# Slot counts of the value tiles and the shared scratch tiles in the fused two-layer graph kernel

A Trainium2 kernel in Tile, reviewed for correctness before it was run.

## The reference

~~~python
import numpy as np
import jax
import jax.numpy as jnp
def _softmax(x, axis=-1):
    return jax.nn.softmax(x, axis=axis)
def _gelu(x):
    return jax.nn.gelu(x, approximate=True)
def _silu(x):
    return jax.nn.silu(x)
def _sigmoid(x):
    return jax.nn.sigmoid(x)
def _layernorm(x, axis=-1, eps=1e-5):
    m = jnp.mean(x, axis=axis, keepdims=True)
    v = jnp.var(x, axis=axis, keepdims=True)
    return (x - m) / jnp.sqrt(v + eps)
def _scatter_add(tgt, idx, src, axis=0):
    return tgt.at[idx].add(src)
def _segment_sum(src, seg, n):
    return jax.ops.segment_sum(src, seg, n)
kernel_name = 'mk_adj_resnorm_d2_adj_512_56dca3'
def setup_inputs(seed: int = 0):
    np.random.seed(seed)
    _w = jnp.asarray
    def _rec_inputs():
        import jax
        import jax.numpy as jnp
        _gk = jax.random.key(seed)
        x = -0.0003929 + 0.9999 * jax.random.normal(jax.random.fold_in(_gk, 1), (64, 256, 512), jnp.float32)
        _a = jax.random.bernoulli(jax.random.fold_in(_gk, 2), 0.03125, (64, 256, 256))
        _a = jnp.logical_or(_a, jnp.swapaxes(_a, -1, -2))
        _a = jnp.logical_or(_a, jnp.eye(256, dtype=bool))
        _af = _a.astype(jnp.float32)
        _af = _af * jax.random.uniform(jax.random.fold_in(_gk, 3), (64, 256, 256), jnp.float32, 0.05, 1)
        adj = _af
        return x, adj
    x, adj = _rec_inputs()
    def _L0_gnn_setup():
        import jax, jax.numpy as jnp
        import numpy as np
        EPS = 1e-06
        key = jax.random.key(seed)
        k1, k2, k3 = jax.random.split(key, 3)
        B, N, F, O = (8, 4096, 512, 512)
        x = jax.random.normal(k1, (B, N, F), dtype=jnp.float32)
        adj = jax.random.uniform(k2, (B, N, N), dtype=jnp.float32)
        W = jax.random.normal(k3, (O, 2 * F), dtype=jnp.float32) * (1.0 / np.sqrt(2 * F))
        return {'x': x, 'adj': adj, 'W': W}
    _L0_gnn_all = _L0_gnn_setup()
    _L0_gnn_in = {k: v for k, v in _L0_gnn_all.items() if k in ('W', )}
    del _L0_gnn_all
    def _L1_gnn_setup():
        import jax, jax.numpy as jnp
        import numpy as np
        EMBED_DIM = 512
        NUM_HEADS = 8
        HEAD_DIM = EMBED_DIM // NUM_HEADS
        SCALE = HEAD_DIM ** (-0.5)
        B, S = (16, 1024)
        key = jax.random.key(seed)
        ks = jax.random.split(key, 12)
        init = lambda k, shape: jax.random.normal(k, shape, dtype=jnp.float32) * EMBED_DIM ** (-0.5)
        return {'x': jax.random.normal(ks[0], (B, S, EMBED_DIM), dtype=jnp.float32), 'adj_matrix': jax.random.uniform(ks[1], (B, S, S), dtype=jnp.float32), 'bond_matrix': jax.random.uniform(ks[2], (B, S, S), dtype=jnp.float32), 'Wq': init(ks[3], (EMBED_DIM, EMBED_DIM)), 'bq': jnp.zeros((EMBED_DIM,), jnp.float32), 'Wk': init(ks[4], (EMBED_DIM, EMBED_DIM)), 'bk': jnp.zeros((EMBED_DIM,), jnp.float32), 'Wv': init(ks[5], (EMBED_DIM, EMBED_DIM)), 'bv': jnp.zeros((EMBED_DIM,), jnp.float32), 'Wo': init(ks[6], (EMBED_DIM, EMBED_DIM)), 'bo': jnp.zeros((EMBED_DIM,), jnp.float32), 'seq_len': S}
    _L1_gnn_all = _L1_gnn_setup()
    _L1_gnn_in = {k: v for k, v in _L1_gnn_all.items() if k in ('Wq', 'bq', 'Wk', 'bk', 'Wv', 'bv', 'Wo', 'bo', )}
    del _L1_gnn_all
    return {
        "x": x,
        "adj": adj,
        "L0_gnn_W": _L0_gnn_in["W"],
        "L1_gnn_Wq": _L1_gnn_in["Wq"],
        "L1_gnn_bq": _L1_gnn_in["bq"],
        "L1_gnn_Wk": _L1_gnn_in["Wk"],
        "L1_gnn_bk": _L1_gnn_in["bk"],
        "L1_gnn_Wv": _L1_gnn_in["Wv"],
        "L1_gnn_bv": _L1_gnn_in["bv"],
        "L1_gnn_Wo": _L1_gnn_in["Wo"],
        "L1_gnn_bo": _L1_gnn_in["bo"],
    }
def reference(x, adj, L0_gnn_W, L1_gnn_Wq, L1_gnn_bq, L1_gnn_Wk, L1_gnn_bk, L1_gnn_Wv, L1_gnn_bv, L1_gnn_Wo, L1_gnn_bo):
    import jax
    import jax.numpy as jnp
    def _L0_gnn_ref(x, adj, W):
        import jax, jax.numpy as jnp
        import numpy as np
        EPS = 1e-06
        deg = jnp.sum(adj, axis=-1, keepdims=True)
        agg = jnp.einsum('bij,bjf->bif', adj, x) / jnp.maximum(deg, EPS)
        cat = jnp.concatenate([x, agg], axis=2)
        out = jnp.einsum('bnf,of->bno', cat, W)
        return jax.nn.relu(out)
    def _L1_gnn_ref(x, adj_matrix, bond_matrix, Wq, bq, Wk, bk, Wv, bv, Wo, bo, seq_len):
        import jax, jax.numpy as jnp
        import numpy as np
        EMBED_DIM = 512
        NUM_HEADS = 8
        HEAD_DIM = EMBED_DIM // NUM_HEADS
        SCALE = HEAD_DIM ** (-0.5)
        B, S = (16, 1024)
        b = x.shape[0]
        def proj(W, bias):
            y = jnp.einsum('bse,fe->bsf', x, W) + bias
            return y.reshape(b, seq_len, NUM_HEADS, HEAD_DIM).transpose(0, 2, 1, 3)
        q, k, v = (proj(Wq, bq), proj(Wk, bk), proj(Wv, bv))
        scores = jnp.einsum('bhqd,bhkd->bhqk', q, k) * SCALE
        mask = (adj_matrix + bond_matrix)[:, None, :, :]
        scores = scores * mask
        attn = jax.nn.softmax(scores, axis=-1)
        ctx = jnp.einsum('bhqk,bhkd->bhqd', attn, v)
        ctx = ctx.transpose(0, 2, 1, 3).reshape(b, seq_len, EMBED_DIM)
        return jnp.einsum('bse,fe->bsf', ctx, Wo) + bo
    x = _layernorm(x + _L0_gnn_ref(x, adj, L0_gnn_W), axis=-1)
    x = _layernorm(x + _L1_gnn_ref(x, adj, adj, L1_gnn_Wq, L1_gnn_bq, L1_gnn_Wk, L1_gnn_bk, L1_gnn_Wv, L1_gnn_bv, L1_gnn_Wo, L1_gnn_bo, 256), axis=-1)
    return x
~~~

## The kernel before

This version deadlocked:

~~~text
DeadlockException: Deadlock detected!
Tile x_4_1107 (needed by I-1108, InstDMACopy from kernel.py::66) is waiting for a slot of tag 'x' of pool 'sb' (bufs=4); all of that tag's slots are held by x_0_117, x_1_284, x_2_396, x_3_680.
Tile xT_4_1223 (needed by I-1224, InstStreamTranspose from kernel.py::209) is waiting for a slot of tag 'xT' of pool 'sb' (bufs=1); all of that tag's slots are held by xT_3_796.
Tile v_1_836 (needed by I-911, InstTensorTensor from kernel.py::332) is waiting for a slot of tag 'v' of pool 'sb' (bufs=1); all of that tag's slots are held by v_0_479.
Tile adj_5_1218 (needed by I-1219, InstDMACopy from kernel.py::66) is waiting for a slot of tag 'adj' of pool 'sb' (bufs=4); all of that tag's slots are held by adj_1_221, adj_2_333, adj_3_445, adj_4_791.
Tile x1T_2_775 (needed by I-783, InstStreamTranspose from kernel.py::146) is waiting for a slot of tag 'x1T' of pool 'sb' (bufs=1); all of that tag's slots are held by x1T_1_429.
If the tiles on a line above must be live at the same time, raise bufs= for their tag or give some of them another tag.
  line 479, in kernel: with tile.TileContext(nc) as tc:
~~~

~~~python
from contextlib import ExitStack
import concourse.bass as bass
import concourse.tile as tile
from concourse import mybir
from concourse._compat import with_exitstack
F32 = mybir.dt.float32
AF = mybir.ActivationFunctionType
ALU = mybir.AluOpType
AX = mybir.AxisListType
P = 128
LN_EPS = 1e-5
DEG_EPS = 1e-6
@with_exitstack
def kernel_body(
    ctx: ExitStack,
    tc: tile.TileContext,
    x: bass.AP,
    adj: bass.AP,
    w0t: bass.AP,
    wqt: bass.AP,
    bq: bass.AP,
    wkt: bass.AP,
    bk: bass.AP,
    wvt: bass.AP,
    bv: bass.AP,
    wot: bass.AP,
    bo: bass.AP,
    out: bass.AP,
):
    nc = tc.nc
    B, N, F = x.shape
    H = 8
    D = F // H
    NT = N // P
    FC = F // P
    G = F // 2
    L = 32
    A = P // L
    QSCALE = 2.0 * D ** -0.5
    const = ctx.enter_context(tc.tile_pool(name="const", bufs=1))
    sb = ctx.enter_context(tc.tile_pool(name="sb", bufs=1))
    small = ctx.enter_context(tc.tile_pool(name="small", bufs=6))
    bounce = ctx.enter_context(tc.tile_pool(name="bounce", bufs=2, space=bass.MemoryType.DRAM))
    banks = ctx.enter_context(tc.tile_pool(name="banks", bufs=8, space=bass.MemoryType.PSUM))
    def bank(name):
        return banks.tile([P, F], F32, tag="ps", name=name)
    def token_rows(tile, dram, a):
        rows = dram.rearrange("(a t l) f -> a l t f", a=A, t=NT)
        return tile[a * L : (a + 1) * L], rows[a]
    xs, adjs, zxs = {}, {}, {}
    def load_turned(b):
        if b >= B:
            return
        zxs[b] = sb.tile([P, A, NT, F // A], F32, tag="z", name=f"z_x_{b}", bufs=3)
        for a in range(A):
            nc.sync.dma_start(
                out=zxs[b][a * L : (a + 1) * L].rearrange("m b t k -> m (b t) k"),
                in_=x[b, :, a * P : (a + 1) * P].rearrange("(g m) k -> m g k", m=L),
            )
    def load_rows(tiles, dram, b, tag):
        if b >= B:
            return
        tiles[b] = sb.tile([P, NT, dram.shape[2]], F32, tag=tag, name=f"{tag}_{b}", bufs=4)
        for a in range(A):
            dst, src = token_rows(tiles[b], dram[b], a)
            nc.sync.dma_start(out=dst, in_=src)
    neg_half = const.tile([P, 1], F32, name="neg_half")
    nc.gpsimd.memset(neg_half, -0.5)
    B11, B21, B22, T1, T2, T3, T4 = range(7)
    w0 = const.tile([P, 7, 2, 2, G], F32, name="w0")
    wqk = const.tile([P, 7, 2, 2, G], F32, name="wqk")
    wv = const.tile([P, 7, 2, G], F32, name="wv")
    wo = const.tile([P, 7, 2, G], F32, name="wo")
    def load_blocks(queue, dst, dram, swapped=False, natural=False):
        for blk, kh, nh in ((B11, 0, 0), (T3, 0, 1), (B21, 1, 0), (B22, 1, 1)):
            nh ^= swapped
            cols = dram[:, nh * G : (nh + 1) * G]
            if natural:
                rows = cols.rearrange("(c p) o -> p c o", p=P)
                queue.dma_start(out=dst(slice(None), blk), in_=rows[:, 2 * kh : 2 * kh + 2])
                continue
            rows = cols.rearrange("(a c l) o -> a l c o", a=A, c=FC)
            for a in range(A):
                queue.dma_start(
                    out=dst(slice(a * L, (a + 1) * L), blk), in_=rows[a, :, 2 * kh : 2 * kh + 2]
                )
    def sum_blocks(engine, w):
        for dst, a, b in ((T1, T3, B11), (T2, B22, T1), (T3, B22, T3), (T4, B21, T2)):
            engine.tensor_tensor(w[:, dst], w[:, a], w[:, b], ALU.subtract)
    load_turned(0)
    load_blocks(nc.scalar, lambda p, k: w0[p, k, :, 1], w0t[F:])
    load_blocks(nc.scalar, lambda p, k: w0[p, k, :, 0], w0t[:F])
    load_rows(adjs, adj, 0, "adj")
    load_rows(xs, x, 0, "x")
    load_blocks(nc.scalar, lambda p, k: wqk[p, k, :, 0], wqt, swapped=True)
    load_blocks(nc.scalar, lambda p, k: wqk[p, k, :, 1], wkt, swapped=True)
    load_blocks(nc.scalar, lambda p, k: wv[p, k], wvt)
    load_blocks(nc.scalar, lambda p, k: wo[p, k], wot, natural=True)
    bqk = const.tile([P, 2, FC], F32, name="bqk")
    nc.scalar.dma_start(out=bqk[:, 0], in_=bq)
    nc.scalar.dma_start(out=bqk[:, 1], in_=bk)
    bvT = const.tile([P, FC], F32, name="bvT")
    nc.scalar.dma_start(out=bvT, in_=bv.rearrange("o (c p) -> p (o c)", p=P))
    bo_sb = const.tile([P, F], F32, name="bo_sb")
    nc.scalar.dma_start(out=bo_sb, in_=bo.to_broadcast([P, F]))
    sum_blocks(nc.vector, w0.rearrange("p k c m o -> p k (c m o)"))
    nc.vector.tensor_scalar(bqk[:, 0], bqk[:, 0], QSCALE, None, ALU.mult)
    for k in (B11, T3, B21, B22):
        nc.vector.tensor_scalar(wqk[:, k, :, 0], wqk[:, k, :, 0], QSCALE, None, ALU.mult)
    sum_blocks(nc.vector, wqk.rearrange("p k c m o -> p k (c m o)"))
    sum_blocks(nc.gpsimd, wv.rearrange("p k c o -> p k (c o)"))
    bv_all = sb.tile([P, FC, P], F32, tag="h", name="bv_all", bufs=4)
    nc.vector.tensor_copy(bv_all, bvT.unsqueeze(2).to_broadcast([P, FC, P]))
    ps = bank("p_bv")
    for n, blocks in enumerate(((B11, B21), (T3, B22))):
        for c in range(FC):
            nc.tensor.matmul(
                ps[:, n * G : (n + 1) * G],
                lhsT=bv_all[:, c],
                rhs=wo[:, blocks[c // 2], c % 2],
                start=(c == 0),
                stop=(c == FC - 1),
            )
    nc.vector.tensor_tensor(bo_sb, ps, bo_sb, ALU.add)
    sum_blocks(nc.gpsimd, wo.rearrange("p k c o -> p k (c o)"))
    def layer_norm(dst, src, tag):
        stats = small.tile([P, 6], F32, tag="stats", name=f"stats_{tag}")
        nc.vector.bn_stats(stats, src)
        mv = small.tile([P, 2], F32, tag="mv", name=f"mv_{tag}")
        nc.vector.bn_aggr(mv, stats)
        ve = small.tile([P, 1], F32, tag="ve", name=f"ve_{tag}")
        nc.gpsimd.tensor_scalar(ve, mv[:, 1:2], LN_EPS, None, ALU.add)
        rstd = small.tile([P, 1], F32, tag="rstd", name=f"rstd_{tag}")
        nc.gpsimd.tensor_tensor(rstd, ve, neg_half, ALU.pow)
        nc.vector.tensor_scalar(dst, src, mv[:, 0:1], rstd, ALU.subtract, ALU.mult)
    def transposed(dst, src, tag):
        C = dst.shape[1]
        way = bounce.tile([NT * A, L, A * C * L], F32, tag=f"way{C}", name=f"way_{tag}")
        nc.sync.dma_start(out=way.rearrange("(t b) m k -> (b m) t k", t=NT), in_=src)
        z = sb.tile([P, NT, A, C * L], F32, tag="z", name=f"z_{tag}", bufs=3)
        for a in range(A):
            nc.sync.dma_start(
                out=z[a * L : (a + 1) * L].rearrange("m t b k -> m (t b) k"),
                in_=way[:, :, a * C * L : (a + 1) * C * L].rearrange("g m k -> m g k"),
            )
        nc.vector.transpose(
            dst.rearrange("p c t (b m) -> p (t b) c m", m=L),
            z.rearrange("p t b (c l) -> p (t b) c l", l=L),
        )
    def transposed_s(dst, src, tag):
        _, _, C, R, _ = dst.shape
        z = sb.tile([P, A, C, R, L], F32, tag="z", name=f"z_{tag}", bufs=3)
        nc.vector.transpose(
            z.rearrange("p a c r l -> p r (a c) l"), src.rearrange("p r (k l) -> p r k l", l=L)
        )
        way = bounce.tile([A, L, A, C * R * L], F32, tag="way_s", name=f"way_{tag}", bufs=4)
        nc.sync.dma_start(
            out=way.rearrange("b l a k -> (b l) (a k)"), in_=z.rearrange("p a c r l -> p (a c r l)")
        )
        for a in range(A):
            nc.sync.dma_start(
                out=dst[a * L : (a + 1) * L].rearrange("l b c r m -> l b (c r m)"),
                in_=way[:, :, a].rearrange("b l k -> l b k"),
            )
    def token_sums(src, tag):
        def block(t, kh):
            return src[:, 2 * kh : 2 * kh + 2, t]
        sums = sb.tile([P, 4, 2, P], F32, tag="sums", name=f"sums_{tag}", bufs=2)
        s1, s2, s3, s4 = (sums[:, k] for k in range(4))
        nc.gpsimd.tensor_tensor(s1, block(1, 0), block(1, 1), ALU.add)
        nc.gpsimd.tensor_tensor(s2, s1, block(0, 0), ALU.subtract)
        nc.gpsimd.tensor_tensor(s3, block(0, 0), block(1, 0), ALU.subtract)
        nc.gpsimd.tensor_tensor(s4, block(0, 1), s2, ALU.subtract)
        return {1: block(0, 0), 2: block(0, 1), 3: s4, 4: block(1, 1), 5: s1, 6: s2, 7: s3}
    WEIGHTS = {1: B11, 2: B21, 3: B22, 4: T4, 5: T1, 6: T2, 7: T3}
    def winograd(multiply, keep, join, last, psums):
        pa, pb, pc = psums
        multiply(5, pc, True)
        m5 = keep(5, pc, 1, 1)
        yield
        multiply(1, pa, True)
        m1 = keep(1, pa, 0, 0)
        yield
        multiply(3, pc, False)
        yield
        multiply(6, pa, False)
        u2 = keep(2, pa, 0, 1)
        yield
        join(0, 1, pc, u2)
        multiply(2, pb, True)
        join(0, 0, pb, m1)
        yield
        multiply(7, pa, False)
        join(1, 1, pa, m5)
        yield
        multiply(4, pa, False)
        last(pa)
        yield
    def together(*works):
        works = [w for w in works if w is not None]
        while works:
            works = [w for w in works if next(w, works) is not works]
    xTs, aTs, x1Ts, qks, vs, sTs, cTs = {}, {}, {}, {}, {}, {}, {}
    xSs, x1Ss, cSs = {}, {}, {}
    def prepare(b):
        xT = sb.tile([P, FC, NT, P], F32, tag="xT", name=f"xT_{b}")
        z = zxs.pop(b)
        for t in range(NT):
            nc.vector.transpose(
                xT[:, :, t].rearrange("p c (b m) -> p b c m", m=L),
                z[:, :, t].rearrange("p b (c l) -> p b c l", l=L),
            )
        xSs[b] = token_sums(xT, f"x_{b}")
        deg = small.tile([P, NT], F32, tag="deg", name=f"deg_{b}")
        nc.vector.tensor_reduce(deg, adjs[b], AX.X, ALU.add)
        nc.vector.tensor_scalar(deg, deg, DEG_EPS, None, ALU.max)
        rdeg = small.tile([P, NT], F32, tag="rdeg", name=f"rdeg_{b}")
        nc.vector.reciprocal(rdeg, deg)
        an = sb.tile([P, NT, N], F32, tag="h", name=f"an_{b}", bufs=4)
        for t in range(NT):
            nc.vector.tensor_scalar(an[:, t], adjs[b][:, t], rdeg[:, t : t + 1], None, ALU.mult)
        aTs[b] = sb.tile([P, NT, NT, P], F32, tag="aT", name=f"aT_{b}")
        transposed(aTs[b], an, f"a_{b}")
    def kept(k, b, what, shape):
        big = len(shape) > 2
        return sb.tile(shape, F32, tag=f"m{k}_{'big' if big else 'small'}", name=f"m{k}_{what}_{b}")
    oys = {}
    def project0(b):
        left = xSs.pop(b)
        oy = sb.tile([P, 2, NT, F], F32, tag="oy", name=f"oy_{b}")
        oys[b] = oy
        pc, pa, pb = (bank(f"p0{s}_{b}").rearrange("p (m o) -> p m o", m=2) for s in "cab")
        def multiply(k, ps, start):
            for c in range(2):
                nc.tensor.matmul(
                    ps,
                    lhsT=left[k][:, c],
                    rhs=w0[:, WEIGHTS[k], c],
                    start=start and c == 0,
                    stop=True,
                    skip_group_check=True,
                )
        def keep(k, ps, t, n):
            m = kept(k, b, "0", [P, 2, G])
            nc.scalar.copy(m, ps)
            return m
        def part(t, n):
            return oy[:, :, t, n * G : (n + 1) * G]
        def join(t, n, ps, m):
            nc.vector.tensor_tensor(part(t, n), ps, m, ALU.add)
        def last(ps):
            nc.scalar.copy(part(1, 0), ps)
        return winograd(multiply, keep, join, last, (pa, pb, pc))
    def layer0(b):
        aT, oy, x1 = aTs.pop(b), oys.pop(b), xs[b]
        for t in range(NT):
            ps = bank(f"pm_{b}_{t}")
            for j in range(NT):
                nc.tensor.matmul(
                    ps, lhsT=aT[:, j, t], rhs=oy[:, 1, j], start=(j == 0), stop=(j == NT - 1)
                )
            h = oy[:, 0, t]
            nc.vector.tensor_tensor(h, ps, h, ALU.add)
            nc.vector.scalar_tensor_tensor(h, h, 0.0, x1[:, t], ALU.max, ALU.add)
            layer_norm(x1[:, t], h, f"0_{b}_{t}")
        x1T = sb.tile([P, FC, NT, P], F32, tag="x1T", name=f"x1T_{b}")
        transposed(x1T, x1, f"x1_{b}")
        for t in range(NT):
            nc.gpsimd.tensor_tensor(x1[:, t], x1[:, t], bo_sb, ALU.add)
        x1Ss[b] = token_sums(x1T, f"x1_{b}")
    def queries_keys(b):
        left = x1Ss[b]
        qk = sb.tile([P, 2, FC, N], F32, tag="qk", name=f"qk_{b}")
        qks[b] = qk
        pc, pa, pb = (bank(f"pq{s}_{b}").rearrange("p (m j q) -> p m j q", m=2, j=2) for s in "cab")
        def multiply(k, ps, start):
            for m in range(2):
                for j in range(2):
                    for c in range(2):
                        nc.tensor.matmul(
                            ps[:, m, j],
                            lhsT=wqk[:, WEIGHTS[k], c, m, j * P : (j + 1) * P],
                            rhs=left[k][:, c],
                            start=start and m == j == c == 0,
                            stop=True,
                            skip_group_check=True,
                        )
        def biased(dst, ps, n):
            for m in range(2):
                for j in range(2):
                    c = 2 * (1 - n) + j
                    nc.scalar.activation(
                        dst[:, m, j], ps[:, m, j], AF.Identity, bias=bqk[:, m, c : c + 1]
                    )
        def keep(k, ps, t, n):
            m = kept(k, b, "q", [P, 2, G]).rearrange("p m (j q) -> p m j q", j=2)
            biased(m, ps, n)
            return m
        def part(t, n):
            return qk[:, :, 2 * (1 - n) : 2 * (1 - n) + 2, t * P : (t + 1) * P]
        def join(t, n, ps, m):
            nc.vector.tensor_tensor(part(t, n), ps, m, ALU.add)
        def last(ps):
            biased(part(1, 0), ps, 0)
        return winograd(multiply, keep, join, last, (pa, pb, pc))
    def thirds(what, b):
        pc, pa, pb = (bank(f"{what}{s}_{b}")[:, :G] for s in "cab")
        return pa, pb, pc
    def right_weights(left, w):
        def multiply(k, ps, start):
            for c in range(2):
                nc.tensor.matmul(
                    ps,
                    lhsT=left[k][:, c],
                    rhs=w[:, WEIGHTS[k], c],
                    start=start and c == 0,
                    stop=True,
                    skip_group_check=True,
                )
        return multiply
    def values(b):
        left = x1Ss.pop(b)
        v = sb.tile([P, NT, F], F32, tag="v", name=f"v_{b}")
        vs[b] = v
        def keep(k, ps, t, n):
            m = kept(k, b, "v", [P, G])
            nc.scalar.copy(m, ps)
            return m
        def part(t, n):
            return v[:, t, n * G : (n + 1) * G]
        def join(t, n, ps, m):
            nc.vector.tensor_tensor(part(t, n), ps, m, ALU.add)
        def last(ps):
            nc.scalar.copy(part(1, 0), ps)
        return winograd(right_weights(left, wv), keep, join, last, thirds("pv", b))
    def attend(b, hps):
        qk, aj = qks[b], adjs[b]
        scs = {(hp, j): bank(f"sc_{b}_{hp}_{j}").rearrange("p (t k) -> p t k", t=NT) for hp in hps for j in range(2)}
        for hp in hps:
            for t in range(NT):
                for j in range(2):
                    d = slice(j * D, (j + 1) * D)
                    nc.tensor.matmul(
                        scs[hp, j][:, t],
                        lhsT=qk[d, 0, hp, t * P : (t + 1) * P],
                        rhs=qk[d, 1, hp].rearrange("d (t b m) -> d b t m", t=NT, m=L),
                        start=True,
                        stop=True,
                    )
        for hp in hps:
            s = sb.tile([P, 2, NT, N], F32, tag="s", name=f"s_{b}_{hp}", bufs=3)
            for j in range(2):
                nc.vector.tensor_tensor(s[:, j], scs[hp, j], aj, ALU.mult)
            nmax = small.tile([P, 2, NT], F32, tag="nmax", name=f"nmax_{b}_{hp}")
            nc.vector.tensor_reduce(nmax, s, AX.X, ALU.max, negate=True)
            total = small.tile([P, 2, NT], F32, tag="total", name=f"total_{b}_{hp}")
            for j in range(2):
                for t in range(NT):
                    nc.scalar.activation(
                        s[:, j, t],
                        s[:, j, t],
                        AF.Exp,
                        bias=nmax[:, j, t : t + 1],
                        accum_out=total[:, j, t : t + 1],
                    )
            rtotal = small.tile([P, 2, NT], F32, tag="rtotal", name=f"rtotal_{b}_{hp}")
            nc.vector.reciprocal(rtotal, total)
            for j in range(2):
                for t in range(NT):
                    nc.vector.tensor_scalar(
                        s[:, j, t], s[:, j, t], rtotal[:, j, t : t + 1], None, ALU.mult
                    )
            sTs[b, hp] = sb.tile([P, A, NT, 2 * NT, L], F32, tag="sT", name=f"sT_{b}_{hp}", bufs=3)
            transposed_s(sTs[b, hp], s.rearrange("p j t k -> p (j t) k"), f"s_{b}_{hp}")
    def context(b, hps):
        if b not in cTs:
            cTs[b] = sb.tile([P, FC, NT, P], F32, tag="ctxT", name=f"ctxT_{b}")
        ps = bank(f"pc_{b}_{hps[0]}").rearrange("p (n q) -> p n q", n=len(hps))
        for n, hp in enumerate(hps):
            sT = sTs.pop((b, hp))
            for c in range(NT):
                for j in range(2):
                    h = 2 * hp + j
                    nc.tensor.matmul(
                        ps[j * D : (j + 1) * D, n],
                        lhsT=vs[b][:, c, h * D : (h + 1) * D],
                        rhs=sT[:, :, c, j * NT : (j + 1) * NT].rearrange("p b t m -> p t b m"),
                        start=(c == 0),
                        stop=(c == NT - 1),
                    )
        nc.scalar.copy(
            cTs[b][:, hps[0] : hps[-1] + 1].rearrange("p n t q -> p n (t q)"), ps
        )
        if hps[-1] == FC - 1:
            cSs[b] = token_sums(cTs[b], f"c_{b}")
    hs = {}
    def project1(b):
        cTs.pop(b)
        left, x1 = cSs.pop(b), xs[b]
        hs[b] = [sb.tile([P, F], F32, tag="h", name=f"h1_{b}_{t}", bufs=4) for t in range(NT)]
        def rest(t, n):
            return x1[:, t, n * G : (n + 1) * G]
        def part(t, n):
            return hs[b][t][:, n * G : (n + 1) * G]
        def keep(k, ps, t, n):
            m = kept(k, b, "o", [P, G])
            nc.vector.tensor_tensor(m, ps, rest(t, n), ALU.add)
            return m
        def join(t, n, ps, m):
            nc.vector.tensor_tensor(part(t, n), ps, m, ALU.add)
        def last(ps):
            nc.vector.tensor_tensor(part(1, 0), ps, rest(1, 0), ALU.add)
        return winograd(right_weights(left, wo), keep, join, last, thirds("po", b))
    def finish(b):
        xs.pop(b)
        for t, h in enumerate(hs.pop(b)):
            layer_norm(h, h, f"1_{b}_{t}")
            for a in range(A):
                rows = out[b].rearrange("(a t l) f -> a t l f", a=A, t=NT)
                nc.sync.dma_start(out=rows[a, t], in_=h[a * L : (a + 1) * L])
    FIRST, SECOND = (0, 1), (2, 3)
    def iteration(i):
        if i + 4 > 0:
            load_turned(i + 4)
        if 0 <= i < B:
            attend(i, FIRST)
        two, end = 0 <= i + 2 < B, 0 <= i - 1 < B
        together(project0(i + 2) if two else None, project1(i - 1) if end else None)
        if end:
            finish(i - 1)
        if i + 3 > 0:
            load_rows(xs, x, i + 3, "x")
        if 0 <= i < B:
            attend(i, SECOND)
            adjs.pop(i)
        if two:
            layer0(i + 2)
        if i + 4 > 0:
            load_rows(adjs, adj, i + 4, "adj")
        if 0 <= i + 3 < B:
            prepare(i + 3)
        if 0 <= i < B:
            context(i, FIRST)
        if 0 <= i + 1 < B:
            together(queries_keys(i + 1), values(i + 1))
        if 0 <= i < B:
            context(i, SECOND)
    with tc.manual_schedule(engines={mybir.EngineType.PE}):
        for i in range(-3, B + 1):
            iteration(i)
def kernel(
    x, adj, L0_gnn_W, L1_gnn_Wq, L1_gnn_bq, L1_gnn_Wk, L1_gnn_bk, L1_gnn_Wv, L1_gnn_bv, L1_gnn_Wo, L1_gnn_bo
):
    import numpy as np
    import concourse.bacc as bacc
    from concourse.bass_utils import run_bass_kernel_spmd
    given = {
        "x": x,
        "adj": adj,
        "w0t": np.asarray(L0_gnn_W).T,
        "wqt": np.asarray(L1_gnn_Wq).T,
        "bq": np.asarray(L1_gnn_bq).reshape(-1, P).T,
        "wkt": np.asarray(L1_gnn_Wk).T,
        "bk": np.asarray(L1_gnn_bk).reshape(-1, P).T,
        "wvt": np.asarray(L1_gnn_Wv).T,
        "bv": np.asarray(L1_gnn_bv).reshape(1, -1),
        "wot": np.asarray(L1_gnn_Wo).T,
        "bo": np.asarray(L1_gnn_bo).reshape(1, -1),
    }
    nc = bacc.Bacc("TRN2", target_bir_lowering=False, num_devices=1)
    arrays, args = {}, []
    for name, a in given.items():
        a = np.ascontiguousarray(a)
        arrays[f"in_{name}_dram"] = a
        args.append(
            nc.dram_tensor(f"in_{name}_dram", a.shape, mybir.dt.from_np(a.dtype), kind="ExternalInput").ap()
        )
    out = nc.dram_tensor("out_dram", x.shape, F32, kind="ExternalOutput").ap()
    with tile.TileContext(nc) as tc:
        kernel_body(tc, *args, out)
    r = run_bass_kernel_spmd(nc, [arrays], core_ids=[0])
    return r.results[0]["out_dram"]
~~~

## The change

The previous build deadlocked because `v_{b+1}` had to be written while `v_b` was still waiting for its second half of context matmuls. The change gives tag `v` two slots, so `values(i + 1)` can run before `context(i, SECOND)` in the fixed TensorE order. To pay for part of that SBUF, tag `h`, shared by `bv_all`, `an` and the final row tiles, goes from four slots to three. The arithmetic of the kernel is meant to stay the same.

~~~diff
--- before.py
+++ after.py
@@ -108,9 +108,9 @@
     for k in (B11, T3, B21, B22):
         nc.vector.tensor_scalar(wqk[:, k, :, 0], wqk[:, k, :, 0], QSCALE, None, ALU.mult)
     sum_blocks(nc.vector, wqk.rearrange("p k c m o -> p k (c m o)"))
     sum_blocks(nc.gpsimd, wv.rearrange("p k c o -> p k (c o)"))
-    bv_all = sb.tile([P, FC, P], F32, tag="h", name="bv_all", bufs=4)
+    bv_all = sb.tile([P, FC, P], F32, tag="h", name="bv_all", bufs=3)
     nc.vector.tensor_copy(bv_all, bvT.unsqueeze(2).to_broadcast([P, FC, P]))
     ps = bank("p_bv")
     for n, blocks in enumerate(((B11, B21), (T3, B22))):
         for c in range(FC):
@@ -215,9 +215,9 @@
         nc.vector.tensor_reduce(deg, adjs[b], AX.X, ALU.add)
         nc.vector.tensor_scalar(deg, deg, DEG_EPS, None, ALU.max)
         rdeg = small.tile([P, NT], F32, tag="rdeg", name=f"rdeg_{b}")
         nc.vector.reciprocal(rdeg, deg)
-        an = sb.tile([P, NT, N], F32, tag="h", name=f"an_{b}", bufs=4)
+        an = sb.tile([P, NT, N], F32, tag="h", name=f"an_{b}", bufs=3)
         for t in range(NT):
             nc.vector.tensor_scalar(an[:, t], adjs[b][:, t], rdeg[:, t : t + 1], None, ALU.mult)
         aTs[b] = sb.tile([P, NT, NT, P], F32, tag="aT", name=f"aT_{b}")
         transposed(aTs[b], an, f"a_{b}")
@@ -319,9 +319,9 @@
                 )
         return multiply
     def values(b):
         left = x1Ss.pop(b)
-        v = sb.tile([P, NT, F], F32, tag="v", name=f"v_{b}")
+        v = sb.tile([P, NT, F], F32, tag="v", name=f"v_{b}", bufs=2)
         vs[b] = v
         def keep(k, ps, t, n):
             m = kept(k, b, "v", [P, G])
             nc.scalar.copy(m, ps)
@@ -396,9 +396,9 @@
     hs = {}
     def project1(b):
         cTs.pop(b)
         left, x1 = cSs.pop(b), xs[b]
-        hs[b] = [sb.tile([P, F], F32, tag="h", name=f"h1_{b}_{t}", bufs=4) for t in range(NT)]
+        hs[b] = [sb.tile([P, F], F32, tag="h", name=f"h1_{b}_{t}", bufs=3) for t in range(NT)]
         def rest(t, n):
             return x1[:, t, n * G : (n + 1) * G]
         def part(t, n):
             return hs[b][t][:, n * G : (n + 1) * G]
~~~

## The check

The check is the build for the chip, then a run in the instruction-level simulator with its race detector on. The run must end, and the outputs must be finite and agree with the reference within bounds. The ways it can end:

A. it passes
B. a data race: two accesses to the same memory (SBUF, PSUM or DRAM) that nothing orders, a PSUM bank conflict among them
C. a semaphore race: a wait that different increments can meet, or an increment or clear that is not ordered with a wait and can change what the wait sees
D. deadlock or hang: instructions wait on each other for ever, whether the build finds the cycle, the simulator stops, or the run times out
E. NaN or inf turns up in an output or on the way
F. wrong values: finite, but they differ from the reference by more than the check allows
G. a read of memory that was never written or still holds another tile's data, or an access out of bounds
H. the build refuses the kernel: no space, an operand or instruction that the hardware rules do not allow, or a check of the builder such as low-precision accumulation
I. the chip stops the program with an error

## The review, before the run

**The reported cycle.** TensorE keeps program order under `tc.manual_schedule`. In `values(1)`, `multiply(4, pa, False)` must wait for `join(1, 1, pa, m5)`, which writes `v_1`. With one slot, `v_1` waited for `context(0, SECOND)`, which comes later on TensorE. With two slots, `v_1` takes the free one, and `v_2` reuses `v_0` after iteration 0. This cycle is closed.

**Tag `h` with three slots.** First writes run `an_{i+2}`, `h1_{i-1}_0`, `h1_{i-1}_1`, `an_{i+3}`. Each `an` is freed by its DMA into `way`, and each `h1` pair by the stores in `finish`. Three slots suffice. All three call sites agree on `bufs=3`.

**SBUF space, per partition.**
- `const`: `w0` 28 KiB, `wqk` 28, `wv` 14, `wo` 14, `bo_sb` 2. That is 86 KiB, plus three tiny tiles.
- `sb`, first part: z 12, x 16, adj 8, h 6, sums 8, xT 4, aT 2, m-big 6, m-small 3 KiB.
- `sb`, second part: oy 8, x1T 4, qk 8, v 8, s 12, sT 12, ctxT 4 KiB. The `sb` total is 121 KiB, against 119 before.
- `small`: nine tags with six slots each. Every tile is padded to 32 B, so this is 1728 B. The three tiny `const` tiles add 96 B.

The total is 207 KiB + 1824 B = 213,792 B. The Trainium skill's SBUF page gives 224 KiB active less 16 KiB of DMA scratch, about 208 KiB or 212,992 B. The new layout is about 800 B over.

The old layout, 2 KiB smaller, fitted with about 1.2 KiB to spare. Dropping one `h` slot returns 2 KiB while the second `v` slot costs 4 KiB. Without padding the tiny tiles take under 0.7 KiB and the sum would just fit, so the verdict rests on that padding. All pools stay open for the whole body, so nothing overlaps.

**Tag `sums`, `bufs=2`, untouched.** At the start of iteration 1 three of its tiles must be live:
- `sums_x1_2`, read until `queries_keys(2)`/`values(2)` near the end of that iteration;
- `sums_x_3`, read by `project0(3)` up to `multiply(7, …)`;
- `sums_c_0`, needed by the first multiply of `project1(0)`.

`together(project0(...), project1(...))` issues `project1`'s `multiply(5, …)` in round one, before `project0`'s `multiply(7, …)` in round six. First writes go `sums_x1_2`, `sums_x_3`, `sums_c_0`, so the last finds both slots held and TensorE stops. If the space check passes, this is a new slot deadlock, and `v` no longer hides it.

**Other tags checked.**
- `sT` (3 slots): the fourth tile waits for `context(i, FIRST)`, which does not depend on it. Safe.
- `x1T` (1 slot): its write waits for `values(i + 1)`. It holds one `z` slot meanwhile, but the `z_s` tiles needed by `context(i, …)` come earlier in order. Safe.
- `qk` and `aT`: the previous tile's readers precede the next write. Safe.
- PSUM: six banks for queries, keys and values plus one for context, out of eight. Safe.

**Accumulation.** Reused banks start with `start=True` on the first matmul. In the `winograd` products, later groups use `start=False` either to add deliberately or to overwrite columns whose bits are clear. The change does not touch this.

**Races, values, uninitialised reads.** Tile generates the ordering, and the change alters no operand, shape or index.

The place that deserves least trust is the SBUF total, with the `sums` slots next. Space should be refused when pools are placed, before scheduling can find the `sums` cycle.

A 2%, B 1%, C 0%, D 39%, E 0%, F 2%, G 1%, H 55%, I 0%.

Forecast: H.

## The result

The version was refused by the build.

~~~text
ValueError: Not enough space for pool "small" with 1.6875 kb per partition, max_allocated=0 in MemoryType.SB. There was 0.75 kb per partition left
  Pool allocated at kernel.py:42
  line 480, in kernel: kernel_body(tc, *args, out)
~~~

## The repair

A later version passed the same check. Against the failing version:

~~~diff
--- before.py
+++ after.py
@@ -165,7 +165,7 @@
     def token_sums(src, tag):
         def block(t, kh):
             return src[:, 2 * kh : 2 * kh + 2, t]
-        sums = sb.tile([P, 4, 2, P], F32, tag="sums", name=f"sums_{tag}", bufs=2)
+        sums = sb.tile([P, 4, 2, P], F32, tag="sums", name=f"sums_{tag}", bufs=3)
         s1, s2, s3, s4 = (sums[:, k] for k in range(4))
         nc.gpsimd.tensor_tensor(s1, block(1, 0), block(1, 1), ALU.add)
         nc.gpsimd.tensor_tensor(s2, s1, block(0, 0), ALU.subtract)
@@ -173,28 +173,30 @@
         nc.gpsimd.tensor_tensor(s4, block(0, 1), s2, ALU.subtract)
         return {1: block(0, 0), 2: block(0, 1), 3: s4, 4: block(1, 1), 5: s1, 6: s2, 7: s3}
     WEIGHTS = {1: B11, 2: B21, 3: B22, 4: T4, 5: T1, 6: T2, 7: T3}
-    def winograd(multiply, keep, join, last, psums):
+    def winograd(multiply, keep, part, psums):
         pa, pb, pc = psums
+        def join(ps, t, n):
+            nc.vector.tensor_tensor(part(t, n), ps, part(t, n), ALU.add)
         multiply(5, pc, True)
-        m5 = keep(5, pc, 1, 1)
+        keep(pc, 1, 1)
         yield
         multiply(1, pa, True)
-        m1 = keep(1, pa, 0, 0)
+        keep(pa, 0, 0)
         yield
         multiply(3, pc, False)
         yield
         multiply(6, pa, False)
-        u2 = keep(2, pa, 0, 1)
-        yield
-        join(0, 1, pc, u2)
+        keep(pa, 0, 1)
+        yield
+        join(pc, 0, 1)
         multiply(2, pb, True)
-        join(0, 0, pb, m1)
+        join(pb, 0, 0)
         yield
         multiply(7, pa, False)
-        join(1, 1, pa, m5)
+        join(pa, 1, 1)
         yield
         multiply(4, pa, False)
-        last(pa)
+        keep(pa, 1, 0)
         yield
     def together(*works):
         works = [w for w in works if w is not None]
@@ -221,9 +223,6 @@
             nc.vector.tensor_scalar(an[:, t], adjs[b][:, t], rdeg[:, t : t + 1], None, ALU.mult)
         aTs[b] = sb.tile([P, NT, NT, P], F32, tag="aT", name=f"aT_{b}")
         transposed(aTs[b], an, f"a_{b}")
-    def kept(k, b, what, shape):
-        big = len(shape) > 2
-        return sb.tile(shape, F32, tag=f"m{k}_{'big' if big else 'small'}", name=f"m{k}_{what}_{b}")
     oys = {}
     def project0(b):
         left = xSs.pop(b)
@@ -240,17 +239,11 @@
                     stop=True,
                     skip_group_check=True,
                 )
-        def keep(k, ps, t, n):
-            m = kept(k, b, "0", [P, 2, G])
-            nc.scalar.copy(m, ps)
-            return m
         def part(t, n):
             return oy[:, :, t, n * G : (n + 1) * G]
-        def join(t, n, ps, m):
-            nc.vector.tensor_tensor(part(t, n), ps, m, ALU.add)
-        def last(ps):
-            nc.scalar.copy(part(1, 0), ps)
-        return winograd(multiply, keep, join, last, (pa, pb, pc))
+        def keep(ps, t, n):
+            nc.scalar.copy(part(t, n), ps)
+        return winograd(multiply, keep, part, (pa, pb, pc))
     def layer0(b):
         aT, oy, x1 = aTs.pop(b), oys.pop(b), xs[b]
         for t in range(NT):
@@ -285,24 +278,16 @@
                             stop=True,
                             skip_group_check=True,
                         )
-        def biased(dst, ps, n):
+        def part(t, n):
+            return qk[:, :, 2 * (1 - n) : 2 * (1 - n) + 2, t * P : (t + 1) * P]
+        def keep(ps, t, n):
             for m in range(2):
                 for j in range(2):
                     c = 2 * (1 - n) + j
                     nc.scalar.activation(
-                        dst[:, m, j], ps[:, m, j], AF.Identity, bias=bqk[:, m, c : c + 1]
+                        part(t, n)[:, m, j], ps[:, m, j], AF.Identity, bias=bqk[:, m, c : c + 1]
                     )
-        def keep(k, ps, t, n):
-            m = kept(k, b, "q", [P, 2, G]).rearrange("p m (j q) -> p m j q", j=2)
-            biased(m, ps, n)
-            return m
-        def part(t, n):
-            return qk[:, :, 2 * (1 - n) : 2 * (1 - n) + 2, t * P : (t + 1) * P]
-        def join(t, n, ps, m):
-            nc.vector.tensor_tensor(part(t, n), ps, m, ALU.add)
-        def last(ps):
-            biased(part(1, 0), ps, 0)
-        return winograd(multiply, keep, join, last, (pa, pb, pc))
+        return winograd(multiply, keep, part, (pa, pb, pc))
     def thirds(what, b):
         pc, pa, pb = (bank(f"{what}{s}_{b}")[:, :G] for s in "cab")
         return pa, pb, pc
@@ -322,17 +307,11 @@
         left = x1Ss.pop(b)
         v = sb.tile([P, NT, F], F32, tag="v", name=f"v_{b}", bufs=2)
         vs[b] = v
-        def keep(k, ps, t, n):
-            m = kept(k, b, "v", [P, G])
-            nc.scalar.copy(m, ps)
-            return m
         def part(t, n):
             return v[:, t, n * G : (n + 1) * G]
-        def join(t, n, ps, m):
-            nc.vector.tensor_tensor(part(t, n), ps, m, ALU.add)
-        def last(ps):
-            nc.scalar.copy(part(1, 0), ps)
-        return winograd(right_weights(left, wv), keep, join, last, thirds("pv", b))
+        def keep(ps, t, n):
+            nc.scalar.copy(part(t, n), ps)
+        return winograd(right_weights(left, wv), keep, part, thirds("pv", b))
     def attend(b, hps):
         qk, aj = qks[b], adjs[b]
         scs = {(hp, j): bank(f"sc_{b}_{hp}_{j}").rearrange("p (t k) -> p t k", t=NT) for hp in hps for j in range(2)}
@@ -370,7 +349,7 @@
                     nc.vector.tensor_scalar(
                         s[:, j, t], s[:, j, t], rtotal[:, j, t : t + 1], None, ALU.mult
                     )
-            sTs[b, hp] = sb.tile([P, A, NT, 2 * NT, L], F32, tag="sT", name=f"sT_{b}_{hp}", bufs=3)
+            sTs[b, hp] = sb.tile([P, A, NT, 2 * NT, L], F32, tag="sT", name=f"sT_{b}_{hp}", bufs=4)
             transposed_s(sTs[b, hp], s.rearrange("p j t k -> p (j t) k"), f"s_{b}_{hp}")
     def context(b, hps):
         if b not in cTs:
@@ -402,15 +381,9 @@
             return x1[:, t, n * G : (n + 1) * G]
         def part(t, n):
             return hs[b][t][:, n * G : (n + 1) * G]
-        def keep(k, ps, t, n):
-            m = kept(k, b, "o", [P, G])
-            nc.vector.tensor_tensor(m, ps, rest(t, n), ALU.add)
-            return m
-        def join(t, n, ps, m):
-            nc.vector.tensor_tensor(part(t, n), ps, m, ALU.add)
-        def last(ps):
-            nc.vector.tensor_tensor(part(1, 0), ps, rest(1, 0), ALU.add)
-        return winograd(right_weights(left, wo), keep, join, last, thirds("po", b))
+        def keep(ps, t, n):
+            nc.vector.tensor_tensor(part(t, n), ps, rest(t, n), ALU.add)
+        return winograd(right_weights(left, wo), keep, part, thirds("po", b))
     def finish(b):
         xs.pop(b)
         for t, h in enumerate(hs.pop(b)):
~~~

## Which parts matter

Each of these was run through the same check:

- only the part of the repair at lines 168 to 168 (from `sums = sb.tile([P, 4, 2, P], F32, tag="sums", name=f"sums_{tag}", bufs`) of the failing version: was refused by the build ("ValueError: Not enough space for pool "sb" with 125 kb per partition, max_allocated=0 in MemoryType.SB. There was 121.75 kb per partition left /   Pool allocated at kernel.py:41 /   line 480, in kernel: kernel_body(tc, *args, out)")
- the repair without its part at lines 168 to 168 (from `sums = sb.tile([P, 4, 2, P], F32, tag="sums", name=f"sums_{tag}", bufs`) of the failing version: deadlocked ("DeadlockException: Deadlock detected! / Tile x_4_1080 (needed by I-1081, InstDMACopy from kernel.py::66) is waiting for a slot of tag 'x' of pool 'sb' (bufs=4); all of that tag's slots are held by x_0_117, x_1_281, x_2_390, x_3_665. / Tile xT_4_1196 (needed by I-1197, InstStreamTranspose from kernel.py::211) is waiting for a slot of tag 'xT' of pool 'sb' (bufs=1); all of that tag's slots are held by xT_3_781.")

## Why

**The fault.** The change adds more SBUF than it gives back. A `v` tile is `[P, NT, F]` in fp32, which is 2 × 512 × 4 B = 4 KiB per partition, so `name=f"v_{b}", bufs=2` adds 4 KiB. A slot of tag `h` is 2 KiB, whether used by `bv_all`, `an` or the `h1` tiles, so going from four slots to three returns 2 KiB. Pool `sb` grows by 2 KiB net.

**The message.** Counting the tags of `sb` in the failing version gives 121 KiB. A run confirms this: with only one more 4 KiB `sums` slot, the tool reports "sb" with 125 kb, with 121.75 kb left for it. So after `sb` takes 121 kb, 0.75 kb remains, as the message says.

Pool `small` is placed next. It has nine tags (`stats`, `mv`, `ve`, `rstd`, `deg`, `rdeg`, `nmax`, `total`, `rtotal`) with `bufs=6`. Padded to 32 B each, that is 9 × 6 × 32 = 1728 B, exactly 1.6875 kb. It is short by 0.9375 kb, or 960 B. With `sb` at 119 KiB, the version before had 2.75 kb left and `small` fitted. The build stops inside `kernel_body`, before any scheduling, so no deadlock could be reported.

**What the repair does about space.** It deletes `kept`. That helper made tags `m5`, `m1` and `m2` in a big form (2 KiB each) and a small form (1 KiB each), 9 KiB in all. `keep` now writes the partial result straight into `part(t, n)`, and `join` adds the PSUM result in place. The scratch is no longer needed, so this is a cure and not a silencing.

The repair spends 4 KiB on a third `sums` slot and 4 KiB on a fourth `sT` slot. `sb` becomes 121 − 9 + 8 = 120 KiB. That leaves 1.75 kb for 1.6875 kb, a margin of 64 B.

**A second fault behind the first.** The repair without its `sums` line gets past the space check and deadlocks. The code order explains it:
- Iteration 0 writes `sums_x1_2` in `layer0(2)`, then `sums_x_3` in `prepare(3)`, then `sums_c_0` in `context(0, SECOND)`.
- Iteration 1 begins its winograd work with `together(project0(3), project1(0))`. The fifth product of `project1(0)` reads `sums_c_0` in round one.
- `project0(3)` reads `sums_x_3` until `multiply(7, pa, False)`, in round six. `sums_x1_2` is read by `queries_keys(2)` and `values(2)`, later still in iteration 1.

With two slots, `sums_c_0` waits for a release that stands behind its own reader on TensorE, whose order is fixed. The printed lines agree: `xT_3` and `x_0` are still held, and both have readers in that same pair of projections. The printed text does not include a `sums` line, so the exact cycle is read from the code.

**What decides, and what is open.** The `sums` line alone is refused by the build. The rest without it deadlocks. So neither of these two parts of the repair passes without the other. No run removes the `sT` slot alone. By the code, its wait is for `context(i, FIRST)`, which does not need the fourth tile, so the line may be unrelated (not run). By the code, a smaller repair would be deleting `kept` and setting `sums` to three slots, with `sT` left at three (not run).

## On a chip

No program is produced, so nothing reaches the chip. The limit itself is real: the Trainium skill's SBUF page gives 224 KiB per partition on trn2, less 16 KiB of DMA-descriptor scratch, and the pools ask for more than what remains. The deadlock behind it is also found at the build, as the part run shows, so it would not reach the chip either.

## The review in hindsight

The review chose the right letter for the right reason. The deciding step was the per-tag sum, "The `sb` total is 121 KiB, against 119 before", joined with nine `small` tags of six 32 B slots at 1728 B. The tool's 1.6875 kb is exactly that number, and the 125 kb of the part run confirms the 121.

Its overrun of "about 800 B" was 160 B low. The tool's figures give 960 B, because 121.75 kb was left for `sb` where the review's numbers imply about 121.9. What takes the 160 B is not shown. The error did not touch the verdict.

Its second suspicion, three live `sums` tiles against two slots, is supported by the run of the repair without that line. It also ordered the two correctly: space is checked before scheduling can find the cycle.

## What to carry to other kernels

When a slot is added to cure a deadlock, sum every pool again per partition, including the pool of tiny tiles: each tiny tile was charged 32 B here, and that decided the build. Compare the bytes added with the bytes returned, since slots of different tags differ in size. Then look for the next tag that the first deadlock hid, by listing which tiles of each tag are live at once in the fixed engine order. Scratch that can be written straight into its destination is a good source of the missing space.
